# A change to a kernel

A Trainium2 kernel in raw Bass. Each change is traced through the code before it is run; then its result is given, and at the end why.

## The kernel

This version passes the check below. Parts that the changes do not touch are left out, as marked.

~~~python
from contextlib import ExitStack
import numpy as np
import concourse.bass as bass
from concourse import mybir
F32 = mybir.dt.float32
BF16 = mybir.dt.bfloat16
U32 = mybir.dt.uint32
I32 = mybir.dt.int32
ALU = mybir.AluOpType
ACT = mybir.ActivationFunctionType
AX = mybir.AxisListType
P = 128
NT = 4
NH, HS = 16, 8
HG = 4
NG = NH // HG
NPART = 3
ROWS = NPART * NPART * HS
SROWS = ROWS + NPART
TOPK = 2
ROW = P + 2
BG = 4
ROUND = 4
NEG = -1e30
EPS = 1e-5
def free_ap(ap, dims, offset=0):
    return bass.AP(ap.tensor, ap.offset + offset, [list(ap.ap[0])] + [list(d) for d in dims])
class Steps:
    def __init__(self, sem, per):
        self.sem, self.per, self.k, self.base = sem, per, 0, 0
    def round(self, n):
        self.base, self.k = n * self.per, 0
    def did(self, instruction):
        self.k += 1
        instruction.then_inc(self.sem, 1)
    def value(self):
        return self.base + self.k
    def closed(self):
        assert self.k == self.per, (self.k, self.per)
def wait(eng, sem, value):
    if isinstance(value, int) and value <= 0:
        return
    eng.wait_ge(sem, value)
P1_UNITS = [(3, (0, 1)), (3, (2, 3)), (2, (0, 1)), (2, (2, 3)), (1, (0, 1, 2, 3)), (0, (0, 1, 2, 3))]
P2_UNITS = ([(0, (h,)) for h in range(HG)] + [(1, (h,)) for h in range(HG)]
            + [(2, (0, 1)), (2, (2, 3))] + [(3, (0, 1, 2, 3))])
P1_N = len(P1_UNITS) * NG
P2_N = len(P2_UNITS)
LN_STEPS = 2 * NT
C_STEPS = LN_STEPS + 1
Z_STEPS = LN_STEPS + NT - 1
SLOTS = [
# ... lines 53 to 60 left out
LATE = " ".join(SLOTS).split().count("late_p")
OFFSET = dict(stats=4, rstd=4, normal=4, X=3, Q=3, cos=3, sin=3, R=3, T=3, second=3, third=3, V=1, p=1, late_p=0, M0=1, M1=0,
              s=0, v=0, mask=0, heads=0, last_v=-1, last_heads=-1, Y=-1, W=-1, zstats=-1, zrstd=-1, Z=-1, residual=-1,
              rstats=-1, rrstd=-1, rnormal=-1, rX=-1, rL=-1, choose=-1, rexp=-1, chosen=-1)
WIDE_STEPS = ("V", "X", "Q", "Y", "W", "T", "p", "rX", "rL")
MISC_STEPS = ("heads", "M")
class Step:
    def __init__(self, what, offset, group, n, unit):
        self.what, self.offset, self.group, self.n, self.unit = what, offset, group, n, unit
def schedule():
    steps, passed, units = [], 0, 0
    for slot, text in enumerate(SLOTS):
        for word in text.split():
# ... lines 74 to 77 left out
            if what in ("last_v", "last_heads"):
                n, group, what = NT - 1, NG - 1, what[len("last_"):]
            elif word == "v3" or what == "heads":
                group = slot - 1
# ... lines 82 to 91 left out
STEPS = schedule()
WIDE_USES = [s for s in STEPS if s.unit is not None]
GATE_UNIT = next(s.unit for s in STEPS if s.what == "rL") % 2
MISC_USES = [s for s in STEPS if s.what in MISC_STEPS]
def program(nc, x, Wq, bq, Wk, bk, Wv, bv, Wp, bp, gate_w, gate_b, w1, b1, w3, b3, w2, b2,
            sw1, sb1, sw3, sb3, sw2, sb2, cos, sin, out):
    B, T, C = x.shape
    E, _, INTER = w1.shape
    HALF = INTER // 2
    CH = [(c, min(P, sw1.shape[1] - c)) for c in range(0, sw1.shape[1], P)]
    NCH = len(CH)
    WIDE = 2 * INTER + P
    TS = B * NT * TOPK
    NBLK = -(-(TS + E) // BG) * BG
    assert T == NT * P and C == P and B % 2 == 0
    SCALE = 1.0 / float(np.sqrt(HS))
    ctx = ExitStack()
    with ctx:
        def sb(name, shape, dt=F32):
            return ctx.enter_context(nc.sbuf_tensor(name, shape, dt))
        def sem(name):
            return ctx.enter_context(nc.semaphore(name))
        x1 = nc.dram_tensor("x1_scratch", [B, T, C], F32, kind="Internal").ap()
        xT_d = nc.dram_tensor("transposed_scratch", [P, B, T], F32, kind="Internal").ap()
        xn_d = nc.dram_tensor("normalised_scratch", [B, T, C], F32, kind="Internal").ap()
        sorted_d = nc.dram_tensor("sorted_scratch", [NBLK * P, ROW], F32, kind="Internal").ap()
        token_d = nc.dram_tensor("token_scratch", [(TS + NBLK) * P, C], F32, kind="Internal").ap()
        parts_d = [nc.dram_tensor(f"parts_scratch{n}", [2, NPART, P, T], BF16, kind="Internal").ap() for n in range(2)]
        wide = [ctx.enter_context(nc.psum_tensor(f"wide{n}", [P, 2, 512], F32)) for n in range(2)]
        score = [ctx.enter_context(nc.psum_tensor(f"score{n}", [P, 512], F32)) for n in range(2)]
        heads_ps = ctx.enter_context(nc.psum_tensor("heads_ps", [P, 512], F32))
        misc = ctx.enter_context(nc.psum_tensor("misc", [P, 512], F32))
        def view(tensor, dtype, dims, offset=0):
            flat = tensor[:].rearrange("p " + " ".join("abcd"[:len(tensor.shape) - 1]) + " -> p ("
                                       + " ".join("abcd"[:len(tensor.shape) - 1]) + ")") if len(tensor.shape) > 2 else tensor[:]
            if flat.dtype != dtype:
                flat = flat.bitcast(dtype)
            steps = [int(np.prod(dims[n + 1:])) for n in range(len(dims))]
            return free_ap(flat, [[a, b] for a, b in zip(steps, dims)], offset)
        ident = sb("ident", [P, P])
        identb = sb("identb", [P, P], BF16)
        maskneg = sb("maskneg", [P, P], BF16)
        cos_sb = sb("cos_sb", [P, NT, HS])
        sin_sb = sb("sin_sb", [P, NT, HS])
        wqkv = sb("wqkv", [P, 3 * P])
        wp = sb("wp", [P, P])
        bqkv_bc = sb("bqkv_bc", [P, 3 * P])
        bp_bc = sb("bp_bc", [P, P])
        blank = sb("blank", [P, NBLK + ROW])
        xt = sb("xt", [P, NT, P])
        xr = sb("xr", [P, NT, P])
        st = sb("st", [P, NT, 6])
        mv = sb("mv", [P, NT, 2])
        rstd = sb("rstd", [P, NT])
        vareps = sb("vareps", [P, NT])
        vareps2 = sb("vareps2", [P, NT])
        vareps3 = sb("vareps3", [P, NT])
        mhalf = sb("mhalf", [P, NT])
        st2 = sb("st2", [P, NT, 6])
        mv2 = sb("mv2", [P, NT, 2])
        rstd2 = sb("rstd2", [P, NT])
        xn = sb("xn", [P, NT, P])
        xnT = [sb(f"xnT{n}", [P, NT * P]) for n in range(2)]
        front = sb("front", [P, 8 * NT * P])
        qk, ra, rb = (view(front, F32, [NT, 2 * P], n * 2 * NT * P) for n in range(3))
        rot = view(front, F32, [NT, 2, P], 6 * NT * P)
        rest = sb("rest", [P, 2, T])
        parts = sb("parts", [P, 2, NPART, T], BF16)
        qk4 = sb("qk4", [P, 4, NH, T], BF16)
        q4 = [qk4[0:96, n, :, :] for n in range(2)]
        k4 = [qk4[0:96, 2 + n, :, :] for n in range(2)]
        VEXT = NT * NH * 32
        values = sb("values", [P, 2 * VEXT + HG * (NT * T - P * NT * (NT - 1) // 2)])
        vext = [view(values, F32, [NT, NH, 32], n * VEXT) for n in range(2)]
        mx = sb("mx", [P, NH, NT])
        mrest = sb("mrest", [NH // 2 * NT, P])
        mparts = [sb(f"mparts{n}", [NH // 2 * NT, NPART, P], BF16) for n in range(2)]
        prob = [view(values, F32, [HG, T - k * P], 2 * VEXT + HG * (k * T - P * k * (k - 1) // 2)) for k in range(NT)]
        oT = sb("oT", [P, T])
        rinv = sb("rinv", [P, NT, HG])
        y = sb("y", [P, NT, P])
        yT = sb("yT", [P, T])
        z = sb("z", [P, NT, P])
        weights_in = sem("weights_in")
        waits_passed = sem("waits_passed")
        ident0 = sem("ident0")
        ident_ready = sem("ident_ready")
        filled = sem("filled")
        rows_filled = sem("rows_filled")
        x_in = sem("x_in")
        xn_step = sem("xn_step")
        xn_ready = sem("xn_ready")
        r_centred = sem("r_centred")
        x_vareps = sem("x_vareps")
        x_rstd = sem("x_rstd")
        z_vareps = sem("z_vareps")
        z_rstd = sem("z_rstd")
        x_transposed = sem("x_transposed")
        xnT_ready = sem("xnT_ready")
        v_made = sem("v_made")
        qk_made = sem("qk_made")
        v_ready = sem("v_ready")
        qk_biased = sem("qk_biased")
        rope_cos = sem("rope_cos")
        rope_sin = sem("rope_sin")
        rotated = sem("rotated")
        qk_transposed = sem("qk_transposed")
        part1_ready = sem("part1_ready")
        rest_ready = sem("rest_ready")
        part2_ready = sem("part2_ready")
        part3_ready = sem("part3_ready")
        parts_out = sem("parts_out")
        shuffled = [[sem("shuffled_even_low"), sem("shuffled_even_high")], [sem("shuffled_odd_low"), sem("shuffled_odd_high")]]
        p1_scores = sem("p1_scores")
        p1_max = sem("p1_max")
        max_transposed = [sem("max_transposed_low"), sem("max_transposed_high")]
        m_step = [sem("m_step_low"), sem("m_step_high")]
        m_ready = [sem("m_ready_low"), sem("m_ready_high")]
        m_in = [sem("m_in_low"), sem("m_in_high")]
        p2_scores = sem("p2_scores")
        exp_done = sem("exp_done")
        masked = sem("masked")
        pv_done = sem("pv_done")
        heads_copied = sem("heads_copied")
        heads_transposed = sem("heads_transposed")
        rinv_ready = sem("rinv_ready")
        y_ready = sem("y_ready")
        y_transposed = sem("y_transposed")
        yT_ready = sem("yT_ready")
        projected = sem("projected")
        xr_in = sem("xr_in")
        z_biased = sem("z_biased")
        z_step = sem("z_step")
        z_ready = sem("z_ready")
        x1_ready = sem("x1_ready")
        x1_out = sem("x1_out")
        N_SHUFFLE = 2 * NPART * 16
        N_W = 10 * 16
        x_v = x.rearrange("b (t p) c -> b p t c", p=P)
        x1_v = x1.rearrange("b (t p) c -> b p t c", p=P)
        out_v = out.rearrange("b (t p) c -> b p t c", p=P)
        row = lambda a: a.rearrange("(o n) -> o n", o=1)
        def iterations(eng, body):
            for i in (-4, -3, -2, -1, 0, 1):
                body(i)
            with eng.Fori(1, B // 2 - 2) as pair:
                body(2 * pair, 0)
                body(2 * pair + 1, 1)
            for i in range(B - 4, B + 1):
                body(i)
        def exists(i, offset):
            return not isinstance(i, int) or 0 <= i + offset < B
        def last_use(i, at, uses, every):
            back = 0
            while True:
                at -= every
                if at < 0:
                    at, back = at + len(uses), back + 1
                if isinstance(i, int) and i - back < -4:
                    return None
                if not isinstance(i, int) or 0 <= i - back + uses[at].offset < B:
                    return i + uses[at].offset - back, uses[at]
        def unit_free(eng, i, step):
            read_by = dict(V=v_ready, X=xnT_ready, Q=qk_biased, Y=yT_ready, W=z_biased, T=rest_ready,
                           rX=r_xT_ready, rL=r_biased)
            last = last_use(i, step.unit, WIDE_USES, 2)
            if last is not None and last[1].what == "p":
                eng.wait_ge(p1_max, last[0] * P1_N + last[1].n + 1)
            elif last is not None:
                eng.wait_ge(read_by[last[1].what], last[0] + 1)
        def misc_free(eng, i, step):
            last = last_use(i, MISC_USES.index(step), MISC_USES, 1)
            if last is not None and last[1].what == "heads":
                eng.wait_ge(y_ready, last[0] * NG + last[1].group + 1)
            elif last is not None:
                eng.wait_ge(m_ready[last[1].n], last[0] + 1)
        def apart(eng):
            eng.sem_inc(waits_passed, 1)
        def par(i, parity):
            return i % 2 if parity is None else parity
        def through(b, e, unit):
            return (unit // 2) * (b - e) + unit
        def until(b, e, unit):
            return (unit // 2) * (b - e)
        block = ctx.enter_context(nc.Block())
        w13_sb = sb("w13_sb", [P, E, 2 * INTER])
        w2_sb = sb("w2_sb", [HALF, E, 2, P])
        sw1_sb = sb("sw1_sb", [P, sw1.shape[1]])
        sw3_sb = sb("sw3_sb", [P, sw1.shape[1]])
        sw2_sb = sb("sw2_sb", [P, NCH, P])
        sb1_col = sb("sb1_col", [P, NCH])
        sb1_half = sb("sb1_half", [P, NCH])
        sb3_col = sb("sb3_col", [P, NCH])
        sb2_bc = sb("sb2_bc", [P, P])
        gw_sb = sb("gw_sb", [P, E])
        gb_bc = sb("gb_bc", [P, E])
        iota_e = sb("iota_e", [P, E])
        iota_blk = sb("iota_blk", [P, NBLK])
        before = sb("before", [P, P], BF16)
        upto = sb("upto", [E, E], BF16)
        onesb = sb("onesb", [P, P], BF16)
        bias_rows = view(front, BF16, [E, WIDE])[0:NPART]
        bias_f = view(xt, F32, [WIDE])[0:E]
        bias_rest = view(xn, F32, [WIDE])[0:E]
        bias_parts = view(parts, BF16, [NPART, WIDE])[0:E]
        xT_all = view(qk4, F32, [B, T])
        lg = sb("lg", [P, NT, E])
        lmax = sb("lmax", [P, NT])
        ex = sb("ex", [P, NT, E])
        esum = sb("esum", [P, NT])
        scores = sb("scores", [P, NT, E])
        top = sb("top", [P, NT, 8])
        topi = sb("topi", [P, NT, 8], U32)
        topf = sb("topf", [P, NT, 8])
        chosen = sb("chosen", [P, TS, E], BF16)
        meta = sb("meta", [P, TS, 2])
        counts = sb("counts", [P, E], BF16)
        earlier = view(vext[0], BF16, [TS, E])
        place_e = view(prob[0], F32, [TS, E])
        place_f = sb("place_f", [P, TS])
        place = sb("place", [P, TS], U32)
        n_f = sb("n_f", [E, 1])
        n_i = sb("n_i", [E, 1], I32)
        nblk_i = sb("nblk_i", [E, 1], I32)
        nblk_b = sb("nblk_b", [E, 1], BF16)
        nblk_f = sb("nblk_f", [E, 1])
        first_of = sb("first_of", [E, E], BF16)
        last_blk = sb("last_blk", [E, 1])
        past = sb("past", [E, NBLK], BF16)
        first_place = sb("first_place", [P, E])
        blk_f = sb("blk_f", [P, NBLK])
        blk_expert = sb("blk_expert", [P, NBLK], I32)
        places = [sb(f"places{n}", [P, NT * TOPK], U32) for n in range(2)]
        W0 = B * T
        s_aT = [[view(qk4, F32, [T], W0 + (n * NCH + c) * T)[0:m] for c, (_, m) in enumerate(CH)] for n in range(2)]
        e_y = [view(qk4, F32, [BG, P], W0 + n * BG * P) for n in range(ROUND)]
        W1 = W0 + 2 * NCH * T
        d_x = [view(qk4, F32, [NT, TOPK, ROW], W1 + n * NT * TOPK * ROW) for n in range(2)]
        e_x = [view(qk4, F32, [BG, ROW], W1 + n * BG * ROW) for n in range(ROUND)]
        W2 = W1 + 2 * NT * TOPK * ROW
        s_h = [view(qk4, F32, [T], W2 + n * T) for n in range(2)]
        s_th = [view(qk4, F32, [T], W2 + (2 + n) * T) for n in range(2)]
        s_s = [view(rest, F32, [T], n * T) for n in range(2)]
        z_all = view(values, F32, [B, NT, P])
        x1_all = view(qk4, F32, [B, NT, P])
        e_id = [sb(f"e_id{n}", [P, BG], U32) for n in range(ROUND)]
        e_xT = [sb(f"e_xT{n}", [P, P]) for n in range(2)]
        e_th = [view(rest, F32, [INTER], n * INTER) for n in range(2)]
        e_s = [view(rest, F32, [INTER], (2 + n) * INTER) for n in range(2)]
        e_a = [view(parts, F32, [INTER], n * INTER) for n in range(2)]
        e_aT = [view(parts, F32, [2, P], 2 * INTER + n * 2 * P)[0:HALF] for n in range(2)]
        NY = 4
        c_y = [view(front, F32, [NT, TOPK, P], n * NT * TOPK * P) for n in range(NY)]
        c_rstd = [sb(f"c_rstd{n}", [P, NT]) for n in range(2)]
        c_nmr = [sb(f"c_nmr{n}", [P, NT]) for n in range(2)]
        c_vareps = [sb(f"c_vareps{n}", [P, NT]) for n in range(2)]
        c_mv = [sb(f"c_mv{n}", [P, NT, 2]) for n in range(2)]
        f_rstd = sb("f_rstd", [P, NT])
        f_mv = sb("f_mv", [P, NT, 2])
        f_st = sb("f_st", [P, NT, 6])
        f_fw = sem("f_fw")
        bias_step = sem("bias_step")
        bias_split = sem("bias_split")
        sb1_halved = sem("sb1_halved")
        bias_in = sem("bias_in")
        zeroed = sem("zeroed")
        r_step = sem("r_step")
        r_vareps = sem("r_vareps")
        r_rstd = sem("r_rstd")
        r_normalised = sem("r_normalised")
        r_stored = sem("r_stored")
        r_transposed = sem("r_transposed")
        r_xT_ready = sem("r_xT_ready")
        r_kept = sem("r_kept")
        r_back = sem("r_back")
        r_logits = sem("r_logits")
        r_biased = sem("r_biased")
        r_shifted = sem("r_shifted")
        r_exp = sem("r_exp")
        g_step = sem("g_step")
        r_chosen = sem("r_chosen")
        p_counts = sem("p_counts")
        p_step = sem("p_step")
        p_total = sem("p_total")
# ... lines 376 to 415 left out
        N_FW = 16 * (11 + 2 * NCH)
        N_IDENT = 9
        NZ = NBLK // 9
        GROUPS = NBLK // BG
        ROUNDS = GROUPS // ROUND
# ... lines 421 to 424 left out
        token_v = token_d[0:TS * P, :].rearrange("(b t p k) c -> b p t (k c)", b=B, t=NT, p=P)
        def both(eng, sems, rounds, unit):
            for s in sems:
                eng.wait_ge(s, rounds // 2 * unit)
        def batches(eng, body):
            body(0, 0)
            body(1, 1)
            with eng.Fori(1, B // 2) as pair:
                body(2 * pair, 0)
                body(2 * pair + 1, 1)
        def rounds(eng, body):
            for j in range(ROUND):
                body(0, j, False)
            with eng.Fori(1, ROUNDS - 1) as r:
                for j in range(ROUND):
                    body(r, j, False)
            for j in range(ROUND):
                body(ROUNDS - 1, j, j == ROUND - 1)
        @block.sync
        def _(sp):
# ... lines 445 to 451 left out
            def maxima_in(b, e, half):
                sp.wait_ge(m_ready[half], b + 1)
                for r in range(NPART):
                    sp.dma_start(q4[e][ROWS + r:ROWS + r + 1, half * NH // 2:(half + 1) * NH // 2, :],
                                 mparts[half][:, r, :]).then_inc(m_in[half], 16)
            def shuffle(b, e, half):
                hs_ = slice(half * NH // 2, (half + 1) * NH // 2)
                at = half * NH // 2 * T
                for a in range(NPART):
# ... lines 461 to 466 left out
                    sp.dma_start(k4[e][rows, hs_, :],
                                 bass.AP(k_all.tensor, k_all.offset + at, [[NH * T, HS], [P * T, NPART], [1, NH // 2 * T]])
                                 ).then_inc(shuffled[e][half], 16)
            def body(i, parity=None):
                e = par(i, parity)
                if exists(i, -1):
                    wait(sp, x1_ready, i - 1)
                    apart(sp)
                    sp.dma_start(xr[:], x_v[i - 1]).then_inc(xr_in, 16)
                if exists(i, 4):
                    wait(sp, xn_ready, i + 4)
                    apart(sp)
                    sp.dma_start(xt[:], x_v[i + 4]).then_inc(x_in, 16)
                if exists(i, 0):
                    maxima_in(i, e, 1)
                if exists(i, 2):
                    wait(sp, p2_scores, i * P2_N * NG + P2_N * NG // 2)
                    apart(sp)
                    if isinstance(i, int) and i < 0:
                        sp.wait_ge(rows_filled, 2)
                    sp.wait_ge(parts_out, 16 * (i + 3))
                    shuffle(i + 2, e, 0)
                if exists(i, -1):
                    sp.wait_ge(x1_ready, i)
                    apart(sp)
                    sp.dma_start(x1_v[i - 1], z[:]).then_inc(x1_out, 16)
                if exists(i, 1):
                    maxima_in(i + 1, 1 - e, 0)
                if exists(i, -1):
                    sp.wait_ge(r_normalised, i)
                    apart(sp)
                    sp.dma_start(xn_v[i - 1], z[:]).then_inc(r_stored, 16)
                    sp.wait_ge(r_xT_ready, i)
                    apart(sp)
                    sp.dma_start(xT_d[:, i - 1, :], yT[:]).then_inc(r_kept, 16)
                if exists(i, 2):
                    wait(sp, p2_scores, (i + 1) * P2_N * NG)
                    apart(sp)
                    shuffle(i + 2, e, 1)
                if exists(i, 3):
                    sp.wait_ge(part1_ready, i + 4)
                    apart(sp)
                    sp.wait_ge(part3_ready, 2 * (i + 4))
                    if not isinstance(i, int) or i >= -1:
                        for half in range(2):
                            sp.wait_ge(shuffled[1 - e][half], through(i + 1, 1 - e, N_SHUFFLE))
                    sp.dma_start(parts_d[1 - e].rearrange("s a p t -> p (s a) t"),
                                 parts[:].rearrange("p s a t -> p (s a) t")).then_inc(parts_out, 16)
            iterations(sp, body)
            sp.wait_ge(r_kept, 16 * B)
            sp.dma_start(xT_all, xT_d).then_inc(r_back, 16)
            sp.wait_ge(r_stored, 16 * B)
            sp.wait_ge(r_chosen, B)
            def dispatch(b, e):
                if not (isinstance(b, int) and b < 2):
                    sp.wait_ge(d_out[e], until(b, e, 16 * NT * TOPK))
                    apart(sp)
                for k in range(TOPK):
                    sp.dma_start(d_x[e][:, :, k, 0:P], xn_v[b]).then_inc(d_in[e], 16)
            dispatch(0, 0)
            dispatch(1, 1)
            with sp.Fori(1, B // 2) as pair:
                dispatch(2 * pair, 0)
                dispatch(2 * pair + 1, 1)
            both(sp, d_out, B, 16 * NT * TOPK)
            def block_in(r, j):
                if not (isinstance(r, int) and r < 1):
                    sp.wait_ge(e_ready, BG * (ROUND * (r - 1) + j + 1))
                    apart(sp)
                    sp.wait_ge(ids_ready, ROUND * (r - 1) + j + 1)
                    apart(sp)
                sp.dma_start(e_x[j], sorted_g[ROUND * r + j]).then_inc(e_in[j], 16)
# ... lines 539 to 541 left out
            sp.wait_ge(x1_out, 16 * B)
            with sp.Fori(1, ROUNDS) as r:
                for j in range(ROUND):
                    block_in(r, j)
# ... lines 546 to 549 left out
            def tokens_in(b):
                if b >= NY:
                    sp.wait_ge(c_added, b - NY + 1)
                sp.dma_start(c_y[b % NY].rearrange("p t k c -> p t (k c)"), token_v[b]).then_inc(c_in[b % NY], 16)
# ... lines 554 to 563 left out
        def _(pool):
# ... lines 565 to 586 left out
            def inverse_deviation(out_, var, added, before, done, sums=vareps):
                apart(pool)
                nc.gpsimd.tensor_scalar(sums[:, 0:out_.shape[1]], var, EPS, None, ALU.add).then_inc(added, 1)
                pool.wait_ge(added, before + 1)
                nc.gpsimd.tensor_tensor(out_, sums[:, 0:out_.shape[1]], mhalf[:, 0:out_.shape[1]],
                                        ALU.pow).then_inc(done, 1)
            def normalised(src, mv_, rstd_, dst, centred, done, b):
                nc.gpsimd.tensor_tensor(dst[:], src[:], free_ap(mv_[:, 0, :], [[2, NT], [0, P]]), ALU.subtract).then_inc(centred, 1)
                pool.wait_ge(centred, b + 1)
                nc.gpsimd.tensor_tensor(dst[:], dst[:], free_ap(rstd_[:], [[1, NT], [0, P]]), ALU.mult).then_inc(done, 1)
            def body(i, parity=None):
                if isinstance(i, int) and i == -3:
                    pool.wait_ge(x_rstd, 1)
                    for n in range(2):
                        nc.gpsimd.memset(k4[n][64:96, :, :], 1.0).then_inc(rows_filled, 1)
                        pool.wait_ge(rows_filled, n + 1)
                for step in STEPS:
                    if not exists(i, step.offset):
                        continue
                    b, n = i + step.offset, step.n
                    if step.what == "rstd":
                        pool.wait_ge(xn_step, (b + 1) * LN_STEPS)
                        inverse_deviation(rstd[:], mv[:].rearrange("p t s -> p (t s)")[:, 1:2 * NT:2], x_vareps, b, x_rstd)
                    elif step.what == "zrstd":
                        pool.wait_ge(z_step, b * Z_STEPS + LN_STEPS)
                        inverse_deviation(rstd2[:], mv2[:].rearrange("p t s -> p (t s)")[:, 1:2 * NT:2], z_vareps, b, z_rstd,
                                          vareps2)
                    elif step.what == "rnormal":
                        pool.wait_ge(x1_out, 16 * (b + 1))
                        pool.wait_ge(r_rstd, b + 1)
                        normalised(z, f_mv, f_rstd, z, r_centred, r_normalised, b)
                    elif step.what == "rrstd":
                        pool.wait_ge(r_step, (b + 1) * LN_STEPS)
                        inverse_deviation(f_rstd[:], f_mv[:].rearrange("p t s -> p (t s)")[:, 1:2 * NT:2], r_vareps, b, r_rstd,
                                          vareps3)
                    elif step.what == "mask":
                        pool.wait_ge(exp_done, b * P2_N * NG + P2_N * step.group + (4, 8, 10, 11)[n])
                        apart(pool)
                        nc.gpsimd.affine_select(
                            out=prob[n][:, :, 0:P], in_=prob[n][:, :, 0:P], compare_op=ALU.is_ge, fill=0.0,
                            base=0, pattern=[[0, HG], [1, P]], channel_multiplier=-1).then_inc(masked, 1)
                    elif step.what == "sin":
                        if n == 0:
                            pool.wait_ge(qk_biased, b + 1)
                            wait(pool, rotated, b)
                        nc.gpsimd.tensor_tensor(
                            free_ap(rb[:, n, :], [[HS, 2 * NH], [2, HS // 2], [1, 2]]),
                            free_ap(qk[:, n, :], [[HS, 2 * NH], [2, HS // 2], [-1, 2]], 1),
                            free_ap(sin_sb[:, n, :], [[0, 2 * NH], [2, HS // 2], [1, 2]]),
                            ALU.mult).then_inc(rope_sin, 1)
                    elif step.what == "R":
                        pool.wait_ge(rope_cos, b + 1)
                        pool.wait_ge(rope_sin, NT * (b + 1))
                        wait(pool, qk_transposed, b)
                        heads_first = [[P, 2 * NT], [HS, NH], [1, HS]]
                        nc.gpsimd.tensor_tensor(free_ap(rot[:, 0, 0, :], [[P, 2 * NT], [1, NH], [NH, HS]]),
                                                free_ap(ra[:, 0, :], heads_first), free_ap(rb[:, 0, :], heads_first),
                                                ALU.add).then_inc(rotated, 1)
                    elif step.what == "residual":
                        pool.wait_ge(z_ready, b + 1)
                        pool.wait_ge(xr_in, 16 * (b + 1))
                        nc.gpsimd.tensor_tensor(z[:], z[:], xr[:], ALU.add).then_inc(x1_ready, 1)
                    elif step.what == "third":
                        pool.wait_ge(part2_ready, b + 1)
                        nc.gpsimd.tensor_tensor(parts[:, n, 2, :], rest[:, n, :], parts[:, n, 1, :],
                                                ALU.subtract).then_inc(part3_ready, 1)
            pool.wait_ge(ident_ready, N_IDENT)
            pool.wait_ge(weights_in, N_W)
            iterations(pool, body)
            pool.wait_ge(z_rstd, B)
            pool.wait_ge(zeroed, 16 * 9)
            pool.wait_ge(p_done, 5)
            def dispatch(b, e):
                if not (isinstance(b, int) and b < 2):
                    pool.wait_ge(d_out[e], until(b, e, 16 * NT * TOPK))
                apart(pool)
                nc.gpsimd.tensor_copy(places[e][:], place[:].rearrange("p (b n) -> p b n", b=B)[:, b, :]).then_inc(places_ready, 1)
                nc.gpsimd.tensor_copy(d_x[e].rearrange("p t k c -> p (t k) c")[:, :, P:P + 2],
                                      meta[:].rearrange("p (b n) c -> p b n c", b=B)[:, b, :, :]).then_inc(places_ready, 1)
                pool.wait_ge(places_ready, 2 * b + 2)
                apart(pool)
                pool.wait_ge(d_in[e], through(b, e, 16 * TOPK))
                apart(pool)
                for n in range(NT * TOPK):
                    nc.gpsimd.indirect_dma_start(
                        out=sorted_d[:, :], out_offset=bass.IndirectOffsetOnAxis(ap=places[e][:, n:n + 1], axis=0),
                        in_=d_x[e][:, n // TOPK, n % TOPK, :], in_offset=None).then_inc(d_out[e], 16)
            batches(pool, dispatch)
            def home(r, j, last):
                g = ROUND * r + j
                if not (isinstance(r, int) and r < 1):
                    pool.wait_ge(e_stored[j], 16 * BG * r)
                    apart(pool)
                pool.wait_ge(e_in[j], 16 * (r + 1))
                apart(pool)
                nc.gpsimd.tensor_copy(e_id[j][:], e_x[j][:, :, P:P + 1].rearrange("p k c -> p (k c)")).then_inc(ids_ready, 1)
                pool.wait_ge(ids_ready, g + 1)
                for k in range(BG):
                    pool.wait_ge(e_ready, g * BG + k + 1)
                    apart(pool)
                    nc.gpsimd.indirect_dma_start(
                        out=token_d[:, :], out_offset=bass.IndirectOffsetOnAxis(ap=e_id[j][:, k:k + 1], axis=0),
                        in_=e_y[j][:, k, :], in_offset=None).then_inc(e_stored[j], 16)
            rounds(pool, home)
            def root(b):
                pool.wait_ge(c_varied, b + 1)
                if b >= 2:
                    pool.wait_ge(c_normal, NT * (b - 1))
                nc.gpsimd.tensor_tensor(c_rstd[b % 2][:], c_vareps[b % 2][:], mhalf[:], ALU.pow).then_inc(c_rooted, 1)
            def finish(b):
                pool.wait_ge(c_normal, NT * (b + 1))
                nc.gpsimd.tensor_tensor(z_all[:, b, :, :], z_all[:, b, :, :], x1_all[:, b, :, :], ALU.add).then_inc(c_ready, 1)
            pool.wait_ge(x1_in, 16 * B)
            for b in range(B):
                root(b)
                if b >= 1:
                    finish(b - 1)
            finish(B - 1)
        @block.scalar
        def _(act):
            act.wait_ge(x_in, 16)
            for w, s in ((w13_sb[:, :, 0:INTER], w1.rearrange("e d h -> d e h")),
                         (w13_sb[:, :, INTER:], w3.rearrange("e d h -> d e h")),
                         (w2_sb[:, :, 0, :], w2[:, 0:HALF, :].rearrange("e h d -> h e d")),
                         (w2_sb[:, :, 1, :], w2[:, HALF:, :].rearrange("e h d -> h e d")),
                         (sw1_sb[:], sw1), (sw3_sb[:], sw3),
                         (sw2_sb[:, 0:NCH - 1, :], sw2[0:(NCH - 1) * P, :].rearrange("(c h) d -> h c d", h=P)),
                         (sw2_sb[0:CH[-1][1], NCH - 1, :], sw2[CH[-1][0]:, :]),
                         (gw_sb[:], gate_w), (gb_bc[:], row(gate_b).to_broadcast([P, E])),
                         (sb2_bc[:], row(sb2).to_broadcast([P, P]))):
                act.dma_start(w, s).then_inc(f_fw, 16)
            for c, (at, m) in enumerate(CH):
                for col, v in ((sb1_col, sb1), (sb3_col, sb3)):
                    act.dma_start(col[0:m, c:c + 1], v[at:at + m].rearrange("(h o) -> h o", o=1)).then_inc(f_fw, 16)
            act.wait_ge(ident_ready, N_IDENT)
            def clear(n):
                act.dma_start(sorted_z[n], free_ap(blank[:], [[1, NZ], [1, ROW]], n * NZ)).then_inc(zeroed, 16)
            def body(i, parity=None):
                for step in STEPS:
                    if not exists(i, step.offset):
                        continue
                    b, g, n = i + step.offset, step.group, step.n
                    e = par(i, parity) if step.offset % 2 == 0 else 1 - par(i, parity)
                    unit = wide[step.unit % 2] if step.unit is not None else None
                    if step.what == "s":
                        kb, hs_ = P2_UNITS[n]
                        u = g * P2_N + n
                        N = T - kb * P
                        act.wait_ge(p2_scores, b * P2_N * NG + u + 1)
                        wait(act, pv_done, (b * NG + g - 1) * NT + kb + 1)
                        nc.scalar.activation(free_ap(prob[kb][:, hs_[0], :], [[1, N * len(hs_)]]),
                                             score[u % 2][:, 0:N * len(hs_)],
                                             ACT.Exp, scale=SCALE).then_inc(exp_done, 1)
                    elif step.what == "v" and n == NT - 1:
                        act.wait_ge(pv_done, (b * NG + g + 1) * NT)
                        wait(act, heads_transposed, b * NG + g)
                        nc.scalar.activation(oT[:], heads_ps[:], ACT.Copy).then_inc(heads_copied, 1)
                        if isinstance(b, int) and b < 2:
                            clear(b * NG + g)
                            if b * NG + g == 6:
                                clear(7)
                                clear(8)
                    elif step.what == "Y":
                        act.wait_ge(y_transposed, b + 1)
                        wait(act, r_kept, 16 * b)
                        nc.scalar.activation(yT[:], unit[:, 0, :], ACT.Copy).then_inc(yT_ready, 1)
                    elif step.what == "rX":
                        act.wait_ge(r_transposed, b + 1)
                        nc.scalar.activation(yT[:], unit[:, 0, :], ACT.Copy).then_inc(r_xT_ready, 1)
                    elif step.what == "rexp":
                        act.wait_ge(r_shifted, b + 1)
                        nc.scalar.activation(ex[:], lg[:], ACT.Exp).then_inc(r_exp, 1)
                    elif step.what == "X":
                        act.wait_ge(x_transposed, b + 1)
                        wait(act, v_made, b - 1)
                        wait(act, qk_made, b)
                        nc.scalar.activation(xnT[e][:], unit[:, 0, :], ACT.Copy).then_inc(xnT_ready, 1)
                    elif step.what == "T":
                        act.wait_ge(qk_transposed, b + 1)
                        wait(act, parts_out, 16 * b)
                        nc.scalar.activation(parts[:, :, 0, :], unit[:], ACT.Copy).then_inc(part1_ready, 1)
                    elif step.what == "second":
                        act.wait_ge(rest_ready, b + 1)
                        nc.scalar.activation(parts[:, :, 1, :], rest[:], ACT.Copy).then_inc(part2_ready, 1)
            iterations(act, body)
            act.wait_ge(x1_ready, B)
            act.dma_start(bias_f[:, 0:INTER], b1).then_inc(bias_in, 16)
            act.dma_start(bias_f[:, INTER:2 * INTER], b3).then_inc(bias_in, 16)
            act.dma_start(bias_f[:, 2 * INTER:], b2).then_inc(bias_in, 16)
            act.wait_ge(bias_split, 1)
            for r in range(NPART):
                act.dma_start(bias_rows[r:r + 1, :, :], bias_parts[:, r, :]).then_inc(bias_in, 16)
            act.wait_ge(f_fw, N_FW)
            act.wait_ge(sb1_halved, NCH)
            def shared(b, e):
                for c, (_, m) in enumerate(CH):
                    n, f = b * NCH + c, (e + c) % 2
                    act.wait_ge(s_up, n + 1)
                    if not (isinstance(n, int) and n < 2):
                        act.wait_ge(s_silu, n - 1)
                    h = wide[f][0:m, 0, :]
                    nc.scalar.activation(s_th[f][0:m], h, ACT.Tanh, bias=sb1_half[0:m, c:c + 1], scale=0.5).then_inc(s_tanh, 1)
                    nc.scalar.activation(s_h[f][0:m], h, ACT.Identity, bias=sb1_half[0:m, c:c + 1], scale=0.5).then_inc(s_halved, 1)
            batches(act, shared)
            def x_back(n, k):
                act.wait_ge(e_transposed, n + 1)
                if not (isinstance(n, int) and n < 2):
                    act.wait_ge(e_up, n - 1)
                nc.scalar.activation(e_xT[k % 2][:], (heads_ps, misc)[k % 2][:, 0:P], ACT.Copy).then_inc(e_xT_ready, 1)
            def a_back(n, k):
                act.wait_ge(e_across, n + 1)
                if not (isinstance(n, int) and n < 2):
                    act.wait_ge(e_down, n - 1)
                nc.scalar.activation(e_aT[k % 2][:], score[k % 2][0:HALF, 0:2 * P].rearrange("p (a b) -> p a b", a=2),
                                     ACT.Copy).then_inc(e_aT_ready, 1)
            def experts(r, j, last):
                for k in range(BG):
                    n = (ROUND * r + j) * BG + k
                    if not (last and k == BG - 1):
                        x_back(n + 1, k + 1)
                    act.wait_ge(e_up, n + 1)
                    if not (isinstance(n, int) and n < 2):
                        act.wait_ge(e_silu, n - 1)
                    nc.scalar.activation(e_th[k % 2][:], wide[k % 2][:, 0, 0:INTER], ACT.Tanh, scale=0.5).then_inc(e_tanh, 1)
                    if not (isinstance(n, int) and n < 1):
                        a_back(n - 1, k + 1)
            x_back(0, 0)
            rounds(act, experts)
            a_back(NBLK - 1, 1)
            for b in range(B):
                act.wait_ge(c_shift, b + 1)
                for t in range(NT):
                    nc.scalar.activation(z_all[:, b, t, :], z_all[:, b, t, :], ACT.Identity, bias=c_nmr[b % 2][:, t:t + 1],
                                         scale=c_rstd[b % 2][:, t:t + 1]).then_inc(c_normal, 1)
        @block.vector
        def _(dve):
            for n in range(2):
                nc.vector.memset(vext[n], 0.0).then_inc(filled, 1)
            dve.wait_ge(filled, 2)
            for n in range(2):
                nc.vector.memset(vext[n][:, :, :, HS:HS + 1], 1.0).then_inc(filled, 1)
            dve.wait_ge(filled, 4)
            dve.wait_ge(weights_in, N_W)
            ln1 = Steps(xn_step, LN_STEPS)
            ms = [Steps(m_step[n], 3) for n in range(2)]
            zs = Steps(z_step, Z_STEPS)
            def normalised_heads(i, g):
                dve.wait_ge(heads_transposed, i * NG + g + 1)
                hv = misc[:].rearrange("p (t h d) -> p t h d", t=NT, h=HG)
                if g == 0:
                    wait(dve, y_transposed, i)
                nc.vector.reciprocal(rinv[:].rearrange("p t (h o) -> p t h o", o=1), hv[:, :, :, HS:HS + 1]).then_inc(rinv_ready, 1)
                dve.wait_ge(rinv_ready, i * NG + g + 1)
                nc.vector.tensor_tensor(free_ap(y[:, 0, :], [[P, NT], [HS, HG], [1, HS]], g * HG * HS),
                                        hv[:, :, :, 0:HS],
                                        free_ap(rinv[:, 0, :], [[HG, NT], [1, HG], [0, HS]]),
                                        ALU.mult).then_inc(y_ready, 1)
            def statistics(steps, src, st_, mv_):
                for t in range(NT):
                    steps.did(nc.vector.bn_stats(st_[:, t, :], src[:, t, :]))
                dve.wait_ge(steps.sem, steps.value())
                apart(dve)
                for t in range(NT):
                    steps.did(nc.vector.bn_aggr(mv_[:, t, :], st_[:, t, :]))
            def normalised(src, mv_, rstd_, dst, rstd_ready, last):
                dve.wait_ge(*rstd_ready)
                for t in range(NT):
                    ins = nc.vector.tensor_scalar(dst[:, t, :], src[:, t, :], mv_[:, t, 0:1], rstd_[:, t:t + 1],
                                                  ALU.subtract, ALU.mult)
                    last(t, ins)
            rs = Steps(r_step, LN_STEPS)
            gs = Steps(g_step, 5 + 2 * NT)
            def link(ins):
                gs.did(ins)
                dve.wait_ge(g_step, gs.value())
            def over_tiles(ap, step, inner):
                return free_ap(ap, [[step, NT]] + inner)
            def shifted_logits(b, unit):
                dve.wait_ge(r_logits, b + 1)
                gs.round(b)
                nc.vector.tensor_tensor(lg[:], unit[:, 0, 0:NT * E].rearrange("p (t e) -> p t e", t=NT),
                                             over_tiles(gb_bc[:], 0, [[1, E]]), ALU.add).then_inc(r_biased, 1)
                dve.wait_ge(r_biased, b + 1)
                link(nc.vector.tensor_reduce(lmax[:], lg[:], axis=AX.X, op=ALU.max))
                nc.vector.tensor_tensor(lg[:], lg[:], over_tiles(lmax[:], 1, [[0, E]]), ALU.subtract).then_inc(r_shifted, 1)
            def choose(b):
                dve.wait_ge(r_exp, b + 1)
                link(nc.vector.tensor_reduce(esum[:], ex[:], axis=AX.X, op=ALU.add))
                link(nc.vector.reciprocal(esum[:], esum[:]))
                link(nc.vector.tensor_tensor(scores[:], ex[:], over_tiles(esum[:], 1, [[0, E]]), ALU.mult))
                apart(dve)
                for t in range(NT):
                    gs.did(nc.vector.max(top[:, t, :], scores[:, t, :]))
# ... lines 880 to 892 left out
            def body(i, parity=None):
                for step in STEPS:
# ... lines 895 to 923 left out
                    elif step.what == "V":
                        dve.wait_ge(v_made, b + 1)
                        wait(dve, pv_done, (b - 1) * NG * NT)
                        nc.vector.tensor_tensor(
                            free_ap(vext[e][:, 0, 0, :], [[NH * 32, NT], [32, NH], [1, HS]]),
# ... lines 929 to 946 left out
                    elif step.what == "p":
# ... lines 948 to 951 left out
                        L = (j + 1) * P
# ... lines 953 to 981 left out
                    elif step.what == "Z":
                        normalised(z, mv2, rstd2, z, (z_rstd, b + 1),
                                   lambda t, ins: zs.did(ins) if t < NT - 1 else ins.then_inc(z_ready, 1))
                        zs.closed()
            iterations(dve, body)
            dve.wait_ge(p_counts, 1)
            ps = Steps(p_step, 7)
            def pstep(ins):
                ps.did(ins)
                dve.wait_ge(p_step, ps.value())
# ... lines 992 to 1046 left out
            def shared_out(b, e):
                dve.wait_ge(s_down, b + 1)
                nc.vector.tensor_tensor(z_all[:, b, :, :], (heads_ps, misc)[e][:].rearrange("p (t c) -> p t c", t=NT),
                                        free_ap(sb2_bc[:], [[0, NT], [1, P]]), ALU.add).then_inc(s_ready, 1)
            def shared(b, e):
                for c in range(NCH):
                    shared_chunk(b, e, c)
                    if c == 1 and not (isinstance(b, int) and b < 1):
                        shared_out(b - 1, 1 - e)
            batches(dve, shared)
            shared_out(B - 1, 1)
            def expert_out(n, k, r, j):
                dve.wait_ge(e_down, n + 1)
                if k == 0 and not (isinstance(r, int) and r < 1):
                    dve.wait_ge(e_stored[j], 16 * BG * r)
                nc.vector.tensor_scalar(e_y[j][:, k, :], wide[k % 2][:, 1, 0:P], e_x[j][:, k, P + 1:P + 2], None,
                                        ALU.mult).then_inc(e_ready, 1)
# ... lines 1064 to 1098 left out
            def shift(b):
                dve.wait_ge(c_rooted, b + 1)
                if b >= 2:
                    dve.wait_ge(c_normal, NT * (b - 1))
                nc.vector.scalar_tensor_tensor(out=c_nmr[b % 2][:], in0=c_mv[b % 2][:].rearrange("p t s -> p (t s)")[:, 0:2 * NT:2],
                                               scalar=-1.0, in1=c_rstd[b % 2][:], op0=ALU.mult, op1=ALU.mult).then_inc(c_shift, 1)
# ... lines 1105 to 1110 left out
        def _(pe):
# ... lines 1112 to 1114 left out
            def body(i, parity=None):
                for step in STEPS:
# ... lines 1117 to 1123 left out
                    if step.what == "s":
                        kb, hs_ = P2_UNITS[n]
                        u = g * P2_N + n
                        N = T - kb * P
                        if n == 0 and g % (NG // 2) == 0:
                            pe.wait_ge(m_in[g // (NG // 2)], 16 * NPART * (b + 1))
                        wait(pe, exp_done, b * P2_N * NG + u - 1)
                        for k, h4 in enumerate(hs_):
                            h = g * HG + h4
# ... lines 1133 to 1136 left out
                    elif step.what == "v":
                        pe.wait_ge(masked, (b * NG + g) * NT + n + 1)
                        if n == 0:
                            wait(pe, heads_copied, b * NG + g)
                            pe.wait_ge(v_ready, b + 1)
                        for h4 in range(HG):
# ... lines 1143 to 1146 left out
                    elif step.what == "heads":
                        pe.wait_ge(heads_copied, b * NG + g + 1)
                        misc_free(pe, i, step)
                        for t in range(NT):
# ... lines 1151 to 1159 left out
                    elif step.what == "p":
# ... lines 1161 to 1163 left out
                        L = (j + 1) * P
# ... lines 1165 to 1208 left out
                    elif step.what == "Y":
                        pe.wait_ge(y_ready, (b + 1) * NG)
                        for t in range(NT):
                            last = nc.tensor.transpose(unit[:, 0, t * P:(t + 1) * P], y[:, t, :], ident[:])
                        last.then_inc(y_transposed, 1)
                    elif step.what == "W":
# ... lines 1215 to 1218 left out
                        last.then_inc(projected, 1)
            iterations(pe, body)
            pe.wait_ge(r_chosen, B)
            for k in range(E):
# ... lines 1223 to 1241 left out
            def shared(b, e):
                for c, (at, m) in enumerate(CH):
                    n, f = b * NCH + c, (e + c) % 2
                    if not (isinstance(n, int) and n < 2):
                        pe.wait_ge(s_gated, n - 1)
                    for k, w in enumerate((sw1_sb, sw3_sb)):
                        last = nc.tensor.matmul(wide[f][0:m, k, :], w[:, at:at + m], xT_all[:, b, :], start=True, stop=True)
                    last.then_inc(s_up, 1)
                    if c == 1 and not (isinstance(b, int) and b < 1):
                        shared_down(b - 1, 1 - e)
            def shared_down(b, e):
                pe.wait_ge(s_gated, NCH * (b + 1))
                if not (isinstance(b, int) and b < 2):
                    pe.wait_ge(s_ready, b - 1)
                for t in range(NT):
                    for c, (_, m) in enumerate(CH):
                        last = nc.tensor.matmul((heads_ps, misc)[e][:, t * P:(t + 1) * P], s_aT[e][c][:, t * P:(t + 1) * P],
                                                sw2_sb[0:m, c, :], start=(c == 0), stop=(c == NCH - 1))
                last.then_inc(s_down, 1)
# ... lines 1261 to 1264 left out
            def experts_of(g, groups_=1):
                _, values = nc.values_load_multi_w_load_instructions(
                    blk_expert[0:1, bass.ds(g * BG, groups_ * BG)], engines=(mybir.EngineType.PE,), min_val=0, max_val=E - 1,
                    skip_runtime_bounds_check_because="a minimum bounds them where they are made")
                return list(values)
            def x_across(n, k, r, j):
                if k == 0:
                    pe.wait_ge(e_in[j], 16 * (r + 1))
                if not (isinstance(n, int) and n < 2):
                    pe.wait_ge(e_xT_ready, n - 1)
                nc.tensor.transpose((heads_ps, misc)[k % 2][:, 0:P], e_x[j][:, k, 0:P], ident[:]).then_inc(e_transposed, 1)
            def a_across(n, k):
                pe.wait_ge(e_gated, n + 1)
                if not (isinstance(n, int) and n < 2):
                    pe.wait_ge(e_aT_ready, n - 1)
                for half in range(2):
                    last = nc.tensor.transpose(score[k % 2][0:HALF, half * P:(half + 1) * P],
                                               e_a[k % 2][:, half * HALF:(half + 1) * HALF], ident[:])
                last.then_inc(e_across, 1)
            def down(n, k, expert):
                pe.wait_ge(e_aT_ready, n + 1)
                if not (isinstance(n, int) and n < 2):
                    pe.wait_ge(e_ready, n - 1)
                o = wide[k % 2][:, 1, 0:P]
                for half in range(2):
                    nc.tensor.matmul(o, e_aT[k % 2][:, half, :], w2_sb[:, expert, half, :], start=(half == 0), stop=False)
                nc.tensor.matmul(o, onesb[0:NPART, :], bias_rows[:, expert, 2 * INTER:], start=False, stop=True).then_inc(e_down, 1)
# ... lines 1292 to 1314 left out
            def round_of_groups(r, last):
                of = [None] * BG + experts_of(0) if isinstance(r, int) and r == 0 else experts_of(r * ROUND - 1, 2)
                for j in range(ROUND):
                    of = experts(r, j, last and j == ROUND - 1, of, j < ROUND - 1)
                return of
            x_across(0, 0, 0, 0)
            round_of_groups(0, False)
            with pe.Fori(1, ROUNDS - 1) as r:
                round_of_groups(r, False)
            of = round_of_groups(ROUNDS - 1, True)
# ... lines 1325 to 1327 left out
NAMES = ["attn_x", "attn_Wq", "attn_bq", "attn_Wk", "attn_bk", "attn_Wv", "attn_bv", "attn_Wp", "attn_bp",
         "ffn_gate_w", "ffn_gate_b", "ffn_w1", "ffn_b1", "ffn_w3", "ffn_b3", "ffn_w2", "ffn_b2",
         "ffn_sw1", "ffn_sb1", "ffn_sw3", "ffn_sb3", "ffn_sw2", "ffn_sb2"]
def rope_tables(length, dim):
    inv = (np.float32(1.0) / np.float32(10000.0) ** (np.arange(dim // 2, dtype=np.float32) * np.float32(2.0) / np.float32(dim))).astype(np.float32)
    ang = np.arange(length, dtype=np.float32)[:, None] * inv[None, :]
    c = np.repeat(np.cos(ang), 2, axis=1)
    s = np.repeat(np.sin(ang), 2, axis=1) * np.tile(np.array([-1.0, 1.0], np.float32), dim // 2)
    lay = lambda a: np.ascontiguousarray(a.astype(np.float32).reshape(length // P, P, dim).transpose(1, 0, 2))
    return lay(c), lay(s)
def kernel(**inputs):
    import concourse.bacc as bacc
    from concourse.bass_utils import run_bass_kernel_spmd
    nc = bacc.Bacc("TRN2", target_bir_lowering=False, num_devices=1)
# ... lines 1342 to 1345 left out
    for name, a in arrays.items():
        args.append(nc.dram_tensor(name, a.shape, mybir.dt.from_np(a.dtype), kind="ExternalInput").ap())
    out = nc.dram_tensor("out", arrays["attn_x"].shape, F32, kind="ExternalOutput").ap()
# ... lines 1349 to 1352 left out
~~~

## The check

Each version is built for the chip and then run in the instruction-level simulator with its race detector on. The run must end, and the outputs must be finite and agree with the reference within bounds. A version can fail by a data race, a semaphore race, a deadlock, NaN or inf, wrong values, a read of memory that it has not written, or a refusal by the build. The simulator fills memory that was never written with NaN and refuses most reads of bytes that still belong to an earlier tile. The race detector takes semaphore waits and drains, with what follows from them, as order. Queue order serves between TensorE's matmuls and transposes, except in the row-tile case below; on another engine it does not order a compute instruction's write after an earlier compute instruction's read, whatever the distance. It also counts as data races, when nothing orders them, two engines on one PSUM bank and 32-partition quadrant, reads included; two matmuls from different row tiles of one tiling mode into one bank and quadrant; and two Pool instructions in which different Q7 cores both read or both write the same 16 partitions, the cores being counted from each operand's start partition. A wait on an engine's compute instruction covers its earlier compute instructions. Most reads of SBUF or PSUM bytes last written under another tensor's name are refused, padding included.

## Change 1, to the kernel above

~~~diff
--- before.py
+++ after.py
@@ -232,12 +232,7 @@
         out_v = out.rearrange("b (t p) c -> b p t c", p=P)
         row = lambda a: a.rearrange("(o n) -> o n", o=1)
         def iterations(eng, body):
-            for i in (-4, -3, -2, -1, 0, 1):
-                body(i)
-            with eng.Fori(1, B // 2 - 2) as pair:
-                body(2 * pair, 0)
-                body(2 * pair + 1, 1)
-            for i in range(B - 4, B + 1):
+            for i in range(-4, B + 1):
                 body(i)
         def exists(i, offset):
             return not isinstance(i, int) or 0 <= i + offset < B
~~~

### Trace

1. The single hunk alters `iterations`. The static trips -4..1, the `eng.Fori(1, B // 2 - 2)` loop over pairs and the static tail `B-4..B` become one Python loop `range(-4, B + 1)`. Every `body` on sp, pool, act, dve and pe now gets an integer `i` and `parity=None`. No buffer, bank or shape changes. Affected: `par`, `exists`, `last_use`, `wait`, `through`, and each `isinstance(..., int)` branch.

2. Are the same trips covered? The loop gave pair = 1 .. B/2-3, so i = 2 .. B-5. With -4..1 before it and B-4..B after it, the old set is -4..B, B+5 trips. `range(-4, B + 1)` is that set in that order. B is not printed. The assert `B % 2 == 0` holds it even, and the static tail of the passing code begins at B-4.

3. Does the parity change? The old middle trips passed 0 for `2 * pair` and 1 for `2 * pair + 1`. Now `par` returns `i % 2`: i = 2 gives 0, i = 3 gives 1, i = B-5 (odd) gives 1. `shuffle(i + 2, e, 0)`, `parts_d[1 - e]`, `xnT[e]` and `vext[e]` select the same buffers.

4. Does `exists` drop a step? It returned True for a register `i`; now it tests `0 <= i + offset < B`. Offsets run from -1 to 4. At i = 2 the lowest is 1; at i = B-5 the highest is B-1. All steps of the middle trips still exist.

5. Does `last_use` name a different predecessor? The register form accepted the first candidate. With an integer it needs `0 <= i - back + offset < B`. One step back with `every` 1 or 2 wraps at most once, so back is 0 or 1: MISC_USES and WIDE_USES each hold more than two steps, going by `MISC_STEPS` and `WIDE_STEPS`. A lower bound is i = 2, back 1, offset -1, giving 0, which is accepted. The highest is B-5+3 = B-2, accepted. The `i - back < -4` exit is not reached. `unit_free` and `misc_free` therefore wait on the same values for `wide` and `misc`.

6. Does `wait` now skip a needed wait? It returns for an integer value <= 0.
   - sp at i = 2: `x1_ready` 1, `xn_ready` 6, `p2_scores` positive.
   - act "Y" at i = 2: b = 1, `r_kept` 16.
   - act "s" at b = 2, g = 0: `pv_done` (8-1)*4 + kb + 1 = 29 and up.
   - act "X": b = 5, `v_made` 4.
   - dve "V": b = 3, `pv_done` 2*4*4 = 32.
   - pe: `exp_done` at b = 2, u = 0 is 2*11*4 - 1 = 87.
   
   All are positive, so each is emitted. A wait for a value <= 0 orders nothing in any case.

7. Do the `isinstance` branches fire anew?
   - sp `i < 0` (`rows_filled`) is false for i >= 2.
   - `not isinstance(i, int) or i >= -1` stays true, and `through(i + 1, 1 - e, N_SHUFFLE)` at i = 2 is 48*(3-1)+96 = 192, equal to the register value.
   - pool `i == -3` is false.
   - act `isinstance(b, int) and b < 2` guards `clear`, the one branch with a side effect on `sorted_d` and `zeroed`. It sits in step "v", whose offset is 0 (`v=0`) or -1 (`last_v=-1`).

8. The `clear` count, worked through. At i = 2, `last_v` has b = 1, g = NG-1 = 3, n = 3. Formerly b was a register and nothing was cleared there; now `clear(7)` is issued. The old calls were b = 0, g = 0..3 (0..3, with g = 3 at i = 1) and b = 1, g = 0..2 (4..6, at i = 1), plus `clear(7)` and `clear(8)` at index 6. That makes nine DMAs, matching `pool.wait_ge(zeroed, 16 * 9)`. The patch at index 6 exists because trip 2 was dynamic. The new total is ten DMAs, with `sorted_z[7]` written twice and `zeroed` ending at 160. The lines of `schedule` that assign offsets are partly left out; the printed `OFFSET` entry and the `last_v` rewrite to `what = "v"`, n = NT-1, group NG-1 carry this count.

9. Are the two writes of `sorted_z[7]` ordered? Between them ScalarE waits on `p2_scores`, `pv_done`, `heads_transposed` and similar, but never on `zeroed`. The only printed wait on it is pool's, after `iterations`. The Trainium skill, "DMA: Bandwidth & Descriptors", states that two DMAs on one queue are not ordered and only the completion semaphore orders them. The second `clear(7)` in trip 2 is thus an unordered write over the first.

10. The later wait for 144 can be met by different increments among ten, which is a semaphore race. It is reached only after all trips and `z_rstd`, long after trip 2.

11. Program size grows with the unrolled trips; the Trainium skill does not say what limit applies.

12. Weighing: steps 2-7 close. The duplicate DRAM write in trip 2 occurs on every schedule and comes first; the ambiguous `zeroed` wait follows. The forecast is a data race on `sorted_d`.

Verdict before the run: it fails with a data race (chance of passing: 5 in 100).

### Result

The version failed with a data race.

~~~text
RaceCondition: Single-core race (core 0)
WRITE(sorted_scratch) without proper synchronization with prior op WRITE(sorted_scratch) that updates zeroed to 128, but this WRITE only waited on zeroed >= 0. Both are SDMA packets (numbered per (queue, engine) ring, over the whole run, in the order their producers registered them): prior is packets on HWDGE queue of Activation (qActDynamicHW) engines 0,1,2,3,4,5,6,7,8,9,10,11,12,13,14,15 (#24 on engine 0); current is packets on HWDGE queue of Activation (qActDynamicHW) engines 0,1,2,3,4,5,6,7,8,9,10,11,12,13,14,15 (#26 on engine 0): same ring (engine 0), but no packet from #24 up to (not inc [cut]
Prior Instruction I-3325 : ACT DMACopy out=[dt.float32@sorted_scratch_set+1863680:[[130, 128], [16640, 16], [1, 130]]] in=[dt.float32@blank_set+112:[[274, 128], [1, 16], [1, 130]]] queue=qActDynamicHW mode=Copy oob_is_err=True cce_op=AluOpType.bypass single_packet=False ant_dge_precooked=True  update:S[zeroed]+=16
Current Instruction I-3366 : ACT DMACopy out=[dt.float32@sorted_scratch_set+1863680:[[130, 128], [16640, 16], [1, 130]]] in=[dt.float32@blank_set+112:[[274, 128], [1, 16], [1, 130]]] queue=qActDynamicHW mode=Copy oob_is_err=True cce_op=AluOpType.bypass single_packet=False ant_dge_precooked=True  update:S[zeroed]+=16
~~~

## Trying a fix

Steps 8 and 9 found this: offset 1863680 is 7 * 16 * 16640, so both writes are `clear(7)`. The prior takes `zeroed` to 128; the current waited only for 0. Trip 2 now supplies index 7, so the extra `clear(7)` at index 6 must go.

~~~diff
--- before.py
+++ after.py
@@ -740,5 +740,4 @@
                             clear(b * NG + g)
                             if b * NG + g == 6:
-                                clear(7)
                                 clear(8)
                     elif step.what == "Y":
~~~

Index 6 now issues `clear(6)` and `clear(8)`, and trip 2 issues `clear(7)`. Each `sorted_z[n]` is written once, and nine DMAs bring `zeroed` to 144, the value pool waits for, so step 10's surplus also goes. The remaining risk is a left-out branch on an integer `i` or `b` that the first race hid; the printed branches agree with the passing kernel, so a pass is likely. Chance of passing: 91 in 100.

The patched version passed the check.

The run confirms that the second `clear(7)` was the fault; the patched version was not run on a chip. The patch cures it: trip 2 now supplies index 7, and nine DMAs meet `16 * 9`. It adds no wait and gives up no part of the unrolling. `clear(8)` could equally be issued at index 7. The run cannot separate the duplicate write from the surplus increment of step 10, since the deletion removes both.

## Why change 1 failed

The rule comes from the Trainium skill's "DMA: Bandwidth & Descriptors": one queue does not order two DMAs' writes; the completion semaphore does. Before, a register `b` in trip 2 made `isinstance` false.

On a chip the pair copies the same `blank` bytes, so its order is likely harmless, but ten DMAs let 144 be met before all have landed, so a late clear could overwrite scattered rows (not run).

The trace in hindsight. Steps 8 and 9 decided it, and both hold. Step 8 rested on the partly left-out `schedule`, which the destination offset in the message confirms; the "more than two steps" of step 5 rested on the left-out `SLOTS`. The doubt of step 11 is settled: the unrolled program built, and the patched version ran to the end. The second fault, the ambiguous wait for 144 in step 10, was not reached; the patched version lacks it, having nine DMAs.

To carry over. When a hardware loop is unrolled into Python trips, recheck every `isinstance(..., int)` guard with the step's offset applied. Recount the DMAs it now issues against their destinations and the semaphore total waited for.
